# A change to a kernel

A Trainium2 kernel in raw Bass. Each change is traced through the code before it is run; then its result is given, and at the end why.

## The inputs

The reference program's inputs, by name, type and shape:

~~~text
x: float32 [16, 32, 512]
ctx_4096: float32 [16, 512, 512]
L0_xattn_W_lin1: float32 [64, 256]
L0_xattn_b_lin1: float32 [64]
L0_xattn_W_lin2: float32 [64, 256]
L0_xattn_b_lin2: float32 [64]
L0_xattn_W_conv1: float32 [32, 64]
L0_xattn_W_conv2: float32 [64, 64]
L0_xattn_W_conv3: float32 [32, 128]
L0_attn_bv_q: float32 [4, 128]
L0_attn_bv_k: float32 [4, 128]
L0_attn_bv_v: float32 [4, 128]
L0_ffn_gate_w: float32 [8, 512]
L0_ffn_base_w: float32 [512, 512]
L0_ffn_base_b: float32 [512]
L0_ffn_lora_A: float32 [8, 16, 512]
L0_ffn_lora_B: float32 [8, 512, 16]
L1_xattn_Wq: float32 [512, 4096]
L1_xattn_Wk: float32 [512, 1024]
L1_xattn_Wv: float32 [512, 1024]
L1_xattn_Wo: float32 [4096, 512]
L1_xattn_q_norm_w: float32 [128]
L1_xattn_k_norm_w: float32 [128]
L1_attn_w_down: float32 [128, 512]
L1_attn_b_down: float32 [128]
L1_attn_w_up: float32 [512, 128]
L1_attn_b_up: float32 [512]
L1_attn_gate1: float32 []
L1_attn_hy_in_w: float32 [552, 128]
L1_attn_hy_conv_w: float32 [288, 1, 7]
L1_attn_hy_conv_b: float32 [288]
L1_attn_hy_dt_bias: float32 [4]
L1_attn_hy_A_log: float32 [4]
L1_attn_hy_D: float32 [4]
L1_attn_hy_fcD_w: float32 [4, 256]
L1_attn_hy_norm_w: float32 [256]
L1_attn_hy_out_w: float32 [128, 256]
L1_ffn_weight: float32 [512, 512]
L1_ffn_lora_A: float32 [8, 512, 16]
L1_ffn_lora_B: float32 [8, 16, 512]
L1_ffn_gw1: float32 [32, 512]
L1_ffn_gb1: float32 [32]
L1_ffn_ln_gamma: float32 [32]
L1_ffn_ln_beta: float32 [32]
L1_ffn_gw2: float32 [8, 32]
L1_ffn_gb2: float32 [8]
~~~

## The kernel

This version passes the check below. Parts that the changes do not touch are left out, as marked.

~~~python
from contextlib import ExitStack
import numpy as np
import concourse.bass as bass
from concourse import mybir
F32 = mybir.dt.float32
F16 = mybir.dt.float16
BF16 = mybir.dt.bfloat16
I32 = mybir.dt.int32
U32 = mybir.dt.uint32
ALU = mybir.AluOpType
ACT = mybir.ActivationFunctionType
AX = mybir.AxisListType
P = 128
LAT, TOK, DIM = 16, 32, 512
ROWS = LAT * TOK
NT = ROWS // P
# ... lines 17 to 19 left out
METHODS = 4
KNN = 10
C_IN = 32
HEADS = 4
HD = 32
NS = 2
PAIRS = 2
U_ALL = 43
BATCH_U = (8, 8, 8, 8, 8, 3)
U_MAX = 8
# ... lines 30 to 35 stand in the diff
HEAD_POINTS = KNN // 2
EXTRA = TAIL + HEAD_POINTS * KNN
BIG = float(2 ** 20)
OUTS = (32, 64)
INV_SQRT_HD = float(1.0 / np.sqrt(np.float32(HD)))
def chain(eng, sem):
    count = [0]
    def link(ins):
        count[0] += 1
        ins.then_inc(sem, 1)
        eng.wait_ge(sem, count[0])
# ... lines 47 to 49 left out
def semaphores(nc, stack, stage, names):
    return named({n: stack.enter_context(nc.semaphore(f"{stage}_{n}")) for n in names.split()})
def tensors(nc, stack, stage, specs):
    return {n: stack.enter_context(nc.sbuf_tensor(f"{stage}_{n}", shape, dt)) for n, shape, dt in specs}
def release(nc, s):
    numbers = sorted(sem.num for sem in s.all.values())
    first = numbers[0]
    for n, after in zip(numbers, numbers[1:] + [None]):
# ... lines 58 to 61 left out
def custom(ap, offset, dims):
    return bass.AP(ap.tensor, ap.offset + offset, [list(ap.ap[0])] + dims)
def load_constants(nc, g, d):
    with ExitStack() as st:
        s = semaphores(nc, st, "const", "loaded step")
        tgt_f = st.enter_context(nc.sbuf_tensor("tgt_f", [P, DIM + EXTRA], F32))
        msk_f = st.enter_context(nc.sbuf_tensor("msk_f", [P, HD], F32))
        with nc.Block() as block:
            @block.sync
            def _(sp):
# ... lines 72 to 77 stand in the diff
                    sp.dma_start(g.x[:, t, :], d.x[t * P:(t + 1) * P, :]).then_inc(s.loaded, 16)
# ... lines 79 to 85 stand in the diff
                dve.tensor_copy(g.mask[:, :, :],
                                msk_f[:, None, :].broadcast_to([P, 2 * U_MAX, HD])).then_inc(s.step, 1)
        release(nc, s)
def layernorm_and_turn(nc, g, name):
    with ExitStack() as st:
        s = semaphores(nc, st, name, "step var root rstd normed turned copied")
# ... lines 92 to 94 left out
        rstd = st.enter_context(nc.sbuf_tensor(f"{name}_rstd", [P, NT], F32))
        with nc.Block() as block:
            @block.vector
            def _(dve):
                for t in range(NT):
                    dve.bn_stats(stats[:, t, :], g.x[:, t, :]).then_inc(s.step, 1)
                for t in range(NT):
                    dve.wait_ge(s.step, t + 1)
                    dve.bn_aggr(mv[:, t, :], stats[:, t, :]).then_inc(s.var, 1)
                dve.wait_ge(s.root, 1)
                dve.wait_ge(s.var, NT)
                dve.reciprocal(rstd[:, :], root[:, :]).then_inc(s.rstd, 1)
                dve.wait_ge(s.rstd, 1)
                for t in range(NT):
                    dve.tensor_scalar(g.xn[:, t, :], g.x[:, t, :], mv[:, t, 0:1], rstd[:, t:t + 1],
                                      ALU.subtract, ALU.mult).then_inc(s.normed, 1)
            @block.scalar
            def _(act):
                act.wait_ge(s.var, NT)
                act.activation(root[:, :], mv[:, :, 1], ACT.Sqrt, bias=g.eps[:, 0:1]).then_inc(s.root, 1)
                for t in range(NT):
                    act.wait_ge(s.turned, t + 1)
# ... lines 117 to 119 left out
            def _(pe):
                for t in range(NT):
                    pe.wait_ge(s.normed, t + 1)
# ... lines 123 to 125 left out
                    ins.then_inc(s.turned, 1)
        release(nc, s)
def curve_keys(nc, g, d):
    B, N8, NC8 = LAT, 8, DIM // 8
    with ExitStack() as st:
        def sb(name, shape, dt):
            return st.enter_context(nc.sbuf_tensor(name, shape, dt))
        s = semaphores(nc, st, "keys", "loaded step stored quantised reloaded keyed written back turned")
        co = sb("co", [B, 3, DIM], F32)
        lo = sb("c_lo", [B, 3], F32)
        hi = sb("c_hi", [B, 3], F32)
# ... lines 137 to 142 left out
        X = sb("hX", [P, 3, METHODS, NC8], I32)
# ... lines 144 to 146 left out
        S = sb("hS", [P, 3, METHODS, NC8], I32)
# ... lines 148 to 152 left out
        rows = sb("krows", [LAT * METHODS, 2, DIM], F32)
        with nc.Block() as block:
            @block.sync
            def _(sp):
# ... lines 157 to 159 left out
                sp.dma_start(d.q_scratch, qi[:, :, :]).then_inc(s.stored, 16)
                sp.wait_ge(s.stored, 16)
# ... lines 162 to 171 left out
                sp.dma_start(rows[:, 0, :], d.keys_hi.rearrange("b m n -> (b m) n")).then_inc(s.back, 16)
                sp.dma_start(rows[:, 1, :], d.keys_lo.rearrange("b m n -> (b m) n")).then_inc(s.back, 16)
            @block.vector
            def _(dve):
# ... lines 176 to 212 left out
                for bit in range(BITS - 1, 0, -1):
                    low = (1 << bit) - 1
# ... lines 215 to 250 left out
            def _(pe):
                pe.wait_ge(s.back, 32)
                n = LAT * METHODS
                for half in range(2):
                    for c in range(NCH):
                        ins = pe.transpose(g.ps[:, half, c * n:(c + 1) * n], rows[:, half, c * P:(c + 1) * P],
                                           g.ident[0:n, 0:n])
                ins.then_inc(s.turned, 1)
            @block.scalar
            def _(act):
                n = LAT * METHODS
                act.wait_ge(s.turned, 1)
                act.copy(g.key_hi[:, :, :], g.ps[:, 0, 0:NCH * n].rearrange("p (c n) -> p c n", c=NCH))
                act.mul(g.key_lo[:, :, :], g.ps[:, 1, 0:NCH * n].rearrange("p (c n) -> p c n", c=NCH), -1.0)
        release(nc, s)
# ... lines 266 to 277 stand in the diff
                for l in range(2):
                    sp.dma_start(lin[l], d.all[f"lin{l}"]).then_inc(s.loaded, 16)
                    sp.dma_start(conv[l], d.all[f"conv{l}"]).then_inc(s.loaded, 16)
                    sp.dma_start(bias[l], d.all[f"lbias{l}"]).then_inc(s.loaded, 16)
# ... lines 282 to 285 left out
            def _(pool):
                for t in zeroed[4:]:
                    pool.memset(flat(t), 0.0).then_inc(s.zeroed, 1)
# ... lines 289 to 299 left out
            def _(dve):
                link = chain(dve, s.step)
                for t in zeroed[0:4]:
                    dve.memset(flat(t), 0.0).then_inc(s.zeroed, 1)
                dve.wait_ge(s.multiplied, 1)
                dve.wait_ge(s.zeroed, len(zeroed))
                for l in range(2):
# ... lines 307 to 309 left out
                    for h in range(HEADS):
                        at = (h * o) % P
                        link(dve.tensor_copy(cf[l][:, h, at:at + o], g.ps[:, 2 * l, 0:o]))
                    whole, parts = flat(cf[l]), w.wcen[l]
                    for p in range(3):
                        link(dve.tensor_copy(flat(parts[:, p]), whole))
                        if p < 2:
                            link(dve.tensor_tensor(whole, whole, flat(parts[:, p]), ALU.subtract))
        release(nc, s)
def flat(t):
    ap = t if isinstance(t, bass.AP) else t[tuple([slice(None)] * len(t.shape))]
    names = "abcdef"[:len(ap.shape) - 1]
    return ap if len(names) == 1 else ap.rearrange(f"p {' '.join(names)} -> p ({' '.join(names)})")
def graph_layers(nc, g, d):
    with ExitStack() as st:
        w = named(tensors(nc, st, "a", (
# ... lines 326 to 332 stand in the diff
            ("perm", [P, NS, METHODS, NCH, DIM + EXTRA], BF16),
            ("row_hi", [P, 2, METHODS, DIM], F32), ("row_lo", [P, 2, METHODS, DIM], F32),
# ... lines 335 to 345 stand in the diff
            ("dev", [P, 2, 2], F32), ("var", [P, 1], F32), ("rstd", [P, 1], F32), ("half", [P, 1], F32),
            ("peak", [P, 2, 2, 3 * (U_ALL + 1)], F32), ("f", [P, 2, P], F32),
            ("o32", [32, 2, DIM], F32), ("st3", [32, 6], F32), ("mv3", [32, 2], F32), ("r3", [32, 1], F32))))
        w.wnei = [st.enter_context(nc.sbuf_tensor(f"a_wnei{l}", [P, OUTS[l]], F32)) for l in range(2)]
        w.wcen = [st.enter_context(nc.sbuf_tensor(f"a_wcen{l}", [P, 3, 4, P], BF16)) for l in range(2)]
        graph_weights(nc, g, d, w)
        s = semaphores(nc, st, "rank", "rows0 rows1 keyb step above ranked perm")
        with nc.Block() as block:
# ... lines 354 to 368 left out
            def _(act):
                for x in range(NS):
                    keys_there(act, s, x)
# ... lines 372 to 379 stand in the diff
def load_rows(sp, d, w, s, b, n):
    sem = (s.rows0, s.rows1)[n % 2]
    sp.dma_start(w.row_hi[:, n % 2], bcast_rows(d.keys_hi, b)).then_inc(sem, 16)
    sp.dma_start(w.row_lo[:, n % 2], bcast_rows(d.keys_lo, b)).then_inc(sem, 16)
def key_columns(dve, g, w, s, b, n):
    columns = bass.ds(b * METHODS, METHODS)
    dve.tensor_scalar(w.key_b[:, 0, :, :], g.key_hi[:, :, columns], -1.0, None, ALU.mult).then_inc(s.keyb, 1)
    dve.tensor_copy(w.key_b[:, 1, :, :], g.key_lo[:, :, columns]).then_inc(s.keyb, 1)
    keys_there(dve, s, n)
def keys_there(eng, s, n):
    eng.wait_ge(s.keyb, 2 * n + 2)
    eng.wait_ge((s.rows0, s.rows1)[n % 2], 32 * (n // 2 + 1))
def compare_high(act, w, s, i, n):
    m, c = i // NCH, i % NCH
    count = n * METHODS * NCH + i
    if count >= 3:
        act.wait_ge(s.ranked, count - 2)
    act.activation(w.above[:, count % 3, :], w.row_hi[:, n % 2, m, :], ACT.Identity,
                   bias=w.key_b[:, 0, c, m:m + 1]).then_inc(s.above, 1)
def count_below(dve, w, s, i, n):
    m, c = i // NCH, i % NCH
    count = n * METHODS * NCH + i
    dve.wait_ge(s.above, count + 1)
    dve.scalar_tensor_tensor(w.less[:, count % 3, :], w.above[:, count % 3, :], w.key_b[:, 1, c, m:m + 1],
                             w.row_lo[:, n % 2, m, :], ALU.subtract, ALU.is_lt,
                             accum_out=w.rank[:, n % NS, i:i + 1]).then_inc(s.ranked, 1)
def place(dve, g, w, s, x, i, n):
    m, c = i // NCH, i % NCH
    dve.wait_ge(s.ranked, n * METHODS * NCH + i + 1)
    dve.tensor_scalar(w.perm[:, x, m, c, :], g.targets[:, :], w.rank[:, n % NS, i:i + 1], None,
                      ALU.is_equal).then_inc(s.perm, 1)
def graph_rows(nc, g, d, w, s, it, first=False):
    runs = 2 * NS * PAIRS
    NQ = runs * NB
    steps = NQ + 5
    quarter = U_MAX // 2
    halves = [(q, h) for q in range(NQ) for h in range(2) if BATCH_U[q % NB] > quarter * h]
    upto = [sum(x[0] < q for x in halves) for q in range(NQ + 1)]
    def layer(r):
        return r // NS % 2
    def group(r):
# ... lines 421 to 430 left out
    def cols(q, h):
        nu = BATCH_U[q % NB]
        return range(quarter * h, min(quarter * (h + 1), nu))
    with nc.Block() as block:
        @block.sync
        def _(sp):
            def store_rows(sp, j):
                sp.wait_ge(s.out, j + 1)
                sp.dma_start(d.xatt[bass.ds(it * (NS * PAIRS * TOK) + j * TOK, TOK), :],
                             w.o32[:, 1, :]).then_inc(s.stored, 16)
                sp.wait_ge(s.stored, 16 * (j + 1))
            for j in () if first else range(NS * PAIRS):
                if j >= 2:
                    sp.wait_ge(s.ranked, METHODS * NCH * (j - 1))
# ... lines 445 to 450 left out
        def _(pool):
            link = chain(pool, s.pstep)
            def differences(q):
                r, k = divmod(q, NB)
                l, x = layer(r), r % NS
                nu, at = BATCH_U[k], 3 * U_MAX * k
                if k == 0:
                    if made(r):
                        pool.wait_ge(s.sorted, made(r))
                if q >= 2:
                    pool.wait_ge(s.scored, q - 1)
# ... lines 462 to 473 left out
                ins.then_inc(s.x16, 1)
# ... lines 475 to 477 left out
            for step in range(steps):
                r, k, done, last = at_step(step)
                ahead = step + 1 < NQ
                if ahead and k < NB - 1:
                    differences(step + 1)
                if k == 3 and done is not None:
                    pool.wait_ge(s.var, variances(done))
                    pool.tensor_tensor(w.rstd[:, :], w.var[:, :], w.half[:, :], ALU.pow).then_inc(s.rstd, 1)
# ... lines 486 to 496 stand in the diff
        def _(act):
            def keep_gathered(r):
                l, x = layer(r), r % NS
                act.wait_ge(s.gathered, made(r))
                act.copy(w.sorted[:, r % 2, F_LEFT:F_LEFT + DIM], g.ps[:, 0, :])
                act.copy(w.sorted[:, r % 2, F_LEFT + DIM:F_LEFT + DIM + TAIL], g.ps[:, 6, 0:TAIL])
# ... lines 503 to 517 stand in the diff
                    for m in range(METHODS):
                        dst = custom(w.spread[:, p], m * P + m * 8, [[METHODS * P, NCH], [32, HEADS], [1, 8]])
                        src = custom(w.parts[:, p], 0, [[C_IN, NCH], [8, HEADS], [1, 8]])
                        ins = act.copy(dst, src)
                ins.then_inc(s.spread, 1)
            if first:
                spread(0)
                keep_gathered(0)
# ... lines 526 to 532 stand in the diff
                    if step >= 3:
# ... lines 534 to 557 stand in the diff
            def bank7():
                if writes[0]:
                    pe.wait_ge(s.b7r, writes[0])
                writes[0] += 1
            fences = [0]
            def fenced(ins):
                fences[0] += 1
                ins.then_inc(s.rows_of, 1)
            def fence(i):
                pe.wait_ge(s.rows_of, fences[0] - 1 + i)
            def gather(r):
                l, x = layer(r), r % NS
                pe.wait_ge(s.spread, made(r))
# ... lines 571 to 577 stand in the diff
                    for bank, a, n in ((0, 0, DIM), (6, DIM, EXTRA)):
                        pe.matmul(g.ps[:, bank, 0:n], w.spread[:, p, c, m, :], w.perm[:, x, m, c, a:a + n],
                                  start=(i == 0), stop=(i == len(order) - 1))
                order = [(p, m) for p in range(3) for m in range(METHODS)]
                for c in range(NCH):
                    for i, (p, m) in enumerate(order):
                        ins = pe.matmul(g.ps[:, 1, c * P:(c + 1) * P], w.spread[:, p, c, m, :], g.identb[:, :],
                                        start=(i == 0), stop=(i == len(order) - 1))
                ins.then_inc(s.gathered, 1)
            def centre_term(r):
                l = layer(r)
                if made(r):
                    pe.wait_ge(s.sorted, made(r))
# ... lines 591 to 598 left out
                ins.then_inc(s.b7w, 1)
            def turn(q):
                k = q % NB
                pe.wait_ge(s.x16, q + 1)
                if q:
                    pe.wait_ge(s.xT, q)
                if k == 0 and made(q // NB):
                    pe.wait_ge(s.sorted, made(q // NB))
                for u in range(BATCH_U[k]):
                    ins = pe.transpose(g.ps[:, 6, :].bitcast(F16)[:, P * u:P * (u + 1)], flat(w.x16[:, q % 2, u]),
                                       g.ident16[:, :])
# ... lines 610 to 616 stand in the diff
                              skip_group_check=True)
                nu = BATCH_U[q % NB]
                for h in range(HEADS):
                    if h >= 2:
                        fence(h - 2)
                    for u in range(nu):
                        at = (h // 2 * U_MAX + u) * HD
                        for c in range(4):
                            v = w.x16[HD * h:HD * (h + 1), q % 2, u, c, :]
                            ins = pe.matmul(g.ps[HD * c:HD * (c + 1), base + h % 2, at:at + HD], v, v,
# ... lines 627 to 629 left out
                ins.then_inc(s.scored, 1)
            def attention(q, h):
                if not 0 <= q < NQ or (q, h) not in halves:
                    return
# ... lines 634 to 642 stand in the diff
                        fence(c - 2)
# ... lines 644 to 653 stand in the diff
                ins.then_inc(s.part, 1)
            def outputs(q):
# ... lines 656 to 662 stand in the diff
                    row = c * o % P
                    at = c * o // P * 256
                    ins = pe.matmul(g.ps[row:row + o, 7, at:at + nu * HD], w.wnei[l][:, :],
                                    flat(w.att[:, q % 2, c % 2 * 2 + c // 2, 0:nu, :]), start=True, stop=True, skip_group_check=True)
                ins.then_inc(s.b7w, 1)
            def average(l, src):
# ... lines 669 to 672 left out
                ins.then_inc(s.b7w, 1)
            def turn_features(r):
                pe.wait_ge(s.f, r + 1)
                bank7()
                pe.transpose(g.ps[:, 7, 0:P], w.f[:, 0, :], g.ident[:, :]).then_inc(s.b7w, 1)
            def convolve(r):
# ... lines 679 to 684 left out
                for half in range(2):
                    for c in range(2):
                        at = P * (2 * half + c)
                        ins = pe.matmul(out[:, at:at + P], w.w3c[:, c, :], w.f[:, half, :], start=False,
                                        stop=(half == 1 and c == 1), skip_group_check=True)
                ins.then_inc(s.b7w, 1)
# ... lines 691 to 693 left out
            for step in range(steps):
                r, k, done, last = at_step(step)
# ... lines 696 to 699 left out
                if k == 3 and done is not None:
                    pe.wait_ge(s.moments, done + 1)
# ... lines 702 to 713 left out
                if k == 3 and done is not None:
                    pe.wait_ge(s.dev, done + 1)
# ... lines 716 to 719 left out
        def _(dve):
            link = chain(dve, s.dstep)
            reads = [0]
            def bank7():
                reads[0] += 1
                dve.wait_ge(s.b7w, reads[0])
            def features(r):
                at = ((it * (NS * PAIRS) + group(r)) & (LAT - 1)) * C_IN
                link(dve.tensor_copy(w.fn[:, r % NS, :, :], g.xnT[:, :, bass.ds(at, C_IN)]))
            def split(r):
                if made(r) > 1:
                    dve.wait_ge(s.spread, made(r) - 1)
                src = w.fn[:, r % NS]
                for p in range(3):
                    ins = dve.tensor_copy(flat(w.parts[:, p]), flat(src))
                    if p == 2:
                        ins.then_inc(s.parts, 1)
                        return
# ... lines 738 to 773 stand in the diff
                r, k = divmod(q, NB)
                l, nu = layer(r), BATCH_U[k]
                bank7()
                for half in range(l + 1):
                    ins = dve.tensor_tensor(
                        custom(w.h[:, half], 0, [[BLK, nu], [KNN, 3], [1, KNN]]),
                        custom(g.ps[:, 7, :], 256 * half, [[HD, nu], [KNN, 3], [1, KNN]]),
                        custom(w.cterm[:, r % 2, half], 3 * U_MAX * k, [[3, nu], [1, 3], [0, KNN]]), ALU.add)
                    if half < l:
                        link(ins)
                ins.then_inc(s.b7r, 1)
                dve.wait_ge(s.b7r, reads[0])
# ... lines 786 to 790 left out
            def moments(r):
# ... lines 792 to 796 left out
                ins.then_inc(s.moments, 1)
                dve.wait_ge(s.moments, r + 1)
            def deviations(r):
                l = layer(r)
                bank7()
                dve.tensor_copy(w.mean[:, :], g.ps[:, 7, 0:1]).then_inc(s.b7r, 1)
                dve.wait_ge(s.b7r, reads[0])
                link(dve.tensor_scalar(w.dev[:, 0:l + 1, 0], w.mv[:, 0:l + 1, 0], w.mean[:, 0:1], None, ALU.subtract))
                link(dve.tensor_tensor(w.dev[:, 0:l + 1, 0], w.dev[:, 0:l + 1, 0], w.dev[:, 0:l + 1, 0], ALU.mult))
                dve.tensor_tensor(w.dev[:, 0:l + 1, 1], w.dev[:, 0:l + 1, 0], w.mv[:, 0:l + 1, 1],
                                  ALU.add).then_inc(s.dev, 1)
            def variance(r):
                bank7()
                dve.tensor_scalar(w.var[:, :], g.ps[:, 7, 0:1], LN_EPS, None, ALU.add).then_inc(s.b7r, 1)
                dve.wait_ge(s.b7r, reads[0])
                dve.sem_inc(s.var)
            def normalise_features(r):
# ... lines 814 to 818 left out
                dve.wait_ge(s.rstd, variances(r))
                link(dve.tensor_scalar(f, f, w.rstd[:, 0:1], None, ALU.mult))
                dve.scalar_tensor_tensor(flat(f), flat(f), 0.2, flat(f), ALU.mult, ALU.max).then_inc(s.f, 1)
            def keep_rows():
# ... lines 823 to 825 left out
                dve.tensor_scalar(w.mv3[:, 1:2], w.mv3[:, 1:2], LN_EPS, None, ALU.add).then_inc(s.var, 1)
                dve.tensor_scalar(w.o32[:, 0, :], g.ps[0:32, 7, :], w.mv3[:, 0:1], None,
                                  ALU.subtract).then_inc(s.b7r, 1)
                dve.wait_ge(s.b7r, reads[0])
            def finish_rows(r):
                j = group(r)
                dve.wait_ge(s.rstd, variances(r) + 1)
                link(dve.tensor_scalar(w.o32[:, 0, :], w.o32[:, 0, :], w.r3[:, 0:1], None, ALU.mult))
                if j:
                    dve.wait_ge(s.stored, 16 * j)
                dve.scalar_tensor_tensor(w.o32[:, 1, :], w.o32[:, 0, :], 0.2, w.o32[:, 0, :], ALU.mult,
                                         ALU.max).then_inc(s.out, 1)
            if first:
                features(0)
                split(0)
# ... lines 841 to 847 stand in the diff
                    deviations(done)
                if k == 4 and done is not None:
                    if not layer(done):
                        bank7()
                        dve.tensor_copy(flat(w.fn[:, done % NS]), g.ps[:, 7, 0:P]).then_inc(s.b7r, 1)
                        dve.wait_ge(s.b7r, reads[0])
                    else:
                        keep_rows()
                if k == 0 and r < runs:
                    if not layer(r):
                        b = it * (NS * PAIRS) + NS + group(r)
                        key_columns(dve, g, w, s, b & (LAT - 1), group(r))
                    bank7()
                    l = layer(r)
                    dve.tensor_copy(w.cterm[:, r % 2, 0:l + 1, 0:P + 1],
                                    g.ps[:, 7, :].rearrange("p (a n) -> p a n", a=2)[:, 0:l + 1, 0:P + 1])\
                       .then_inc(s.b7r, 1)
                if k == 4 and r < runs:
                    if not layer(r + 1):
# ... lines 867 to 874 stand in the diff
                    normalise(step)
                keep_outputs(step - 3)
                if k == 2 and done is not None:
                    moments(done)
# ... lines 879 to 882 left out
                if r < runs:
                    for i in chunks(k):
                        if layer(r):
# ... lines 886 to 893 stand in the diff
def add_point_attention(nc, g, d):
    with ExitStack() as st:
        s = semaphores(nc, st, "addp", "loaded added")
        y = st.enter_context(nc.sbuf_tensor("addp_y", [P, NT, DIM], F32))
        with nc.Block() as block:
# ... lines 899 to 903 left out
            def _(dve):
                dve.wait_ge(s.loaded, 16 * NT)
                dve.tensor_tensor(flat(g.x), flat(g.x), flat(y), ALU.add).then_inc(s.added, 1)
        release(nc, s)
def bound_attention(nc, g, d):
    with ExitStack() as st:
        def sb(name, shape, dt=F32):
            return st.enter_context(nc.sbuf_tensor("ba_" + name, shape, dt))
        s = semaphores(nc, st, "ba", "loaded step signs bound turned query values scored gate masked mixed added")
# ... lines 913 to 923 left out
        with nc.Block() as block:
# ... lines 925 to 930 left out
            def _(act):
                act.wait_ge(s.loaded, 48)
                act.sign(sgn[:, :, :], vec[:, :, :]).then_inc(s.signs, 1)
                for t in range(NT):
                    act.wait_ge(s.scored, t + 1)
# ... lines 936 to 938 left out
            def _(pe):
# ... lines 940 to 944 left out
                ins.then_inc(s.turned, 1)
                for t in range(NT):
# ... lines 947 to 950 left out
                    ins.then_inc(s.scored, 1)
# ... lines 952 to 961 left out
            def _(dve):
# ... lines 963 to 973 left out
                dve.tensor_tensor(vec[:, :, :], sgn[:, :, :], vec[:, :, :], ALU.add).then_inc(s.bound, 1)
                dve.wait_ge(s.turned, 1)
# ... lines 976 to 991 left out
def experts(nc, g, d, name, hidden, scale, capacity):
    G = hidden or EXPERTS
    n_rows = 4 if hidden else 1
    with ExitStack() as st:
        def sb(nm, shape, dt=F32):
            return st.enter_context(nc.sbuf_tensor(f"{name}_{nm}", shape, dt))
# ... lines 998 to 1005 left out
        low = sb("low", [P, NT, P])
# ... lines 1007 to 1147 left out
Q_HEADS, KV_HEADS, GROUP = 32, 8, 4
CTX = 512
# ... lines 1150 to 1152 left out
AT_B = 4
ATT_SCALE = float(P) ** -0.5
def cross_attention(nc, g, d):
    with ExitStack() as st:
        def sb(name, shape, dt=F32):
            return st.enter_context(nc.sbuf_tensor("ca_" + name, shape, dt))
# ... lines 1159 to 1174 left out
def split_product(pe, out, lhs, rhs):
    last = len(lhs) - 1
# ... lines 1177 to 1179 left out
        ins = pe.matmul(out, lhs[c][1], rhs[c][0], start=False, stop=(c == last))
    return ins
def project_latents(nc, g, d, w, st):
    def sb(name, shape, dt=F32):
        return st.enter_context(nc.sbuf_tensor("pl_" + name, shape, dt))
# ... lines 1185 to 1190 left out
    x16 = sb("x16", [P, 2, NCH, ROWS], F16)
    s_q, s_v = (s.q0, s.q1), (s.vst0, s.vst1)
    n_kv = KV_HEADS + NT * 2
    with nc.Block() as block:
# ... lines 1195 to 1212 left out
        def _(pool):
# ... lines 1214 to 1218 left out
            for weights in (w.wk, w.wv):
                for c in range(NCH):
                    part = parts_of(weights[:, c, :])
# ... lines 1222 to 1298 left out
def attend(nc, g, d, w, st):
    def sb(name, shape, dt=F32):
        return st.enter_context(nc.sbuf_tensor("at_" + name, shape, dt))
    s = semaphores(nc, st, "at", "ctx hi split vl0 vl1 step qb kl klsq k kc sq ms msl root rootl v vc s scaled nmax "
                   "expd norm prob turned pt mixed ot")
    NB, HALF = CTX // P, KV_HEADS // 2
    t = named({})
    t.ctx = g.xn
    t.parts = [flat(x).bitcast(F16).rearrange("p (c a n) -> p c a n", c=NCH, a=2)
               for x in (g.xnT, sb("ctx", [P, NCH, CTX]))]
# ... lines 1309 to 1323 left out
    def split_chunk(pool, b, n, c):
        pool.wait_ge(s.ctx, 16 * n)
        part = t.parts[b % 2]
# ... lines 1327 to 1340 left out
    with nc.Fori(0, LAT // AT_B) as it:
        with nc.Block() as block:
            @block.sync
            def _(sp):
                def load_context(b):
                    if b >= 2:
                        sp.wait_ge(s.split, NCH * (b - 1))
                    group = (it * AT_B + b) & (LAT - 1)
# ... lines 1349 to 1351 left out
                for b in range(AT_B):
                    for half in range(2):
                        if b:
                            sp.wait_ge(s.mixed, KV_HEADS * (b - 1) + HALF * (half + 1))
                        cols = slice(half * 512, (half + 1) * 512)
# ... lines 1357 to 1361 left out
            def _(pool):
                def own_keys(b):
                    at = bass.ds(it * (AT_B * TOK) + b * TOK, TOK)
# ... lines 1365 to 1586 left out
def hydra(nc, g, d):
    with ExitStack() as st:
        def sb(name, shape, dt=F32):
            return st.enter_context(nc.sbuf_tensor("hy_" + name, shape, dt))
# ... lines 1591 to 1611 left out
        w.sp = sb("sp", [P, 4, NT * 2 * NHH])
        w.dA = sb("dA", [P, NT, 2 * NHH])
        w.spread = sb("spread", [P, NT, 2, NHH, SEQ])
# ... lines 1615 to 1684 left out
def hydra_pass(nc, g, w, name, src):
    with ExitStack() as st:
# ... lines 1687 to 1689 left out
        with nc.Block() as block:
# ... lines 1691 to 1760 left out
            def _(dve):
                link = chain(dve, s.step)
                n8 = 2 * NHH
                rows = [w.sp[:, i, :] for i in range(4)]
# ... lines 1765 to 1791 left out
                ins.then_inc(s.spread, 1)
# ... lines 1793 to 1813 left out
                dve.tensor_tensor(w.Gm[:, :, :], g.ps[:, 2, :].rearrange("p (t n) -> p t n", t=NT),
                                  w.same[:, None, :].broadcast_to([P, NT, P]), ALU.mult).then_inc(s.masked, 1)
# ... lines 1816 to 1838 left out
                dve.tensor_reduce(w.ms[:, :], w.y2[:, :, :], AX.X, ALU.add).then_inc(s.ms, 1)
# ... lines 1840 to 1844 left out
def store_result(nc, g, d):
    with ExitStack() as st:
        s = semaphores(nc, st, "fin", "stored")
        with nc.Block() as block:
            @block.sync
            def _(sp):
                for t in range(NT):
                    sp.dma_start(d.out[t * P:(t + 1) * P, :], g.x[:, t, :]).then_inc(s.stored, 16)
                sp.wait_ge(s.stored, 16 * NT)
# ... lines 1854 to 1860 left out
def program(nc, d):
    with ExitStack() as st:
        shared = tensors(nc, st, "g", (("x", [P, NT, DIM], F32), ("xn", [P, NT, DIM], F32), ("xnT", [P, NCH, ROWS], F32),
                                ("ident", [P, P], F32), ("identb", [P, P], BF16), ("eps", [P, 1], F32)))
# ... lines 1865 to 1871 stand in the diff
            load_constants(nc, g, d)
            layernorm_and_turn(nc, g, "ln0")
            curve_keys(nc, g, d)
            graph_layers(nc, g, d)
# ... lines 1876 to 1888 left out
def _layout(i):
# ... lines 1890 to 1895 left out
    for n in range(HEAD_POINTS):
        t += [min(j, n + KNN // 2) for j in range(KNN)]
    out["targets"] = np.array(t, f)
# ... lines 1899 to 1904 stand in the diff
    for l, (perm, name) in enumerate((([2, 0, 3, 1], "1"), ([1, 3, 0, 2], "2"))):
        place = [perm.index(m) for m in range(METHODS)]
        lin = np.asarray(i[f"L0_xattn_W_lin{name}"]).reshape(64, 2, HEADS, 8, METHODS)
# ... lines 1908 to 1912 left out
    for name, at in (("w3a", 0), ("w3b", 32)):
# ... lines 1914 to 1987 left out
~~~

## The check

Each version is built for the chip and then run in the instruction-level simulator with its race detector on. The run must end, and the outputs must be finite and agree with the reference within bounds. A version can fail by a data race, a semaphore race, a deadlock, NaN or inf, wrong values, a read of memory that it has not written, or a refusal by the build. The simulator fills memory that was never written with NaN and refuses most reads of bytes that still belong to an earlier tile.

## Change 1, to the kernel above

~~~diff
--- before.py
+++ after.py
@@ -30,6 +30,7 @@
 NB = len(BATCH_U)
 SC = HEADS * U_MAX * HD
 BLK = 3 * KNN
+SLOTS = HEADS * U_MAX
 F_LEFT = KNN // 2
 F_COLS = F_LEFT + DIM + 8
 TAIL = KNN // 2 - 1
@@ -72,6 +73,7 @@
                 sp.dma_start(g.ident[:, :], d.ident).then_inc(s.loaded, 16)
                 sp.dma_start(tgt_f[:, :], d.targets.partition_broadcast(P)).then_inc(s.loaded, 16)
                 sp.dma_start(msk_f[:, :], d.pointmask).then_inc(s.loaded, 16)
+                sp.dma_start(g.own[:, :], d.own).then_inc(s.loaded, 16)
                 sp.dma_start(g.avg1[:, :], d.avg1).then_inc(s.loaded, 16)
                 sp.dma_start(g.avg2[:, :], d.avg2).then_inc(s.loaded, 16)
                 for t in range(NT):
@@ -79,7 +81,7 @@
             @block.vector
             def _(dve):
                 dve.memset(g.eps[:, :], LN_EPS).then_inc(s.step, 1)
-                dve.wait_ge(s.loaded, 16 * (5 + NT))
+                dve.wait_ge(s.loaded, 16 * (6 + NT))
                 dve.tensor_copy(g.identb[:, :], g.ident[:, :]).then_inc(s.step, 1)
                 dve.tensor_copy(g.ident16[:, :], g.ident[:, :]).then_inc(s.step, 1)
                 dve.tensor_copy(g.targets[:, :], tgt_f[:, :]).then_inc(s.step, 1)
@@ -266,12 +268,12 @@
 def graph_weights(nc, g, d, w):
     with ExitStack() as st:
         s = semaphores(nc, st, "gw", "loaded step zeroed multiplied split")
-        e, rows = flat(w.e), flat(w.row_hi)
+        e, rows = flat(w.fullT), flat(w.row_hi)
         lin = [e[0:64, 256 * l:256 * (l + 1)].rearrange("p (a n) -> p a n", a=2) for l in range(2)]
         conv = [e[0:64, 512 + P * l:512 + P * (l + 1)] for l in range(2)]
         bias = [e[0:64, 768 + l:769 + l] for l in range(2)]
         cf = [rows[:, 512 * l:512 * (l + 1)].rearrange("p (c o) -> p c o", c=4) for l in range(2)]
-        zeroed = (cf[0], cf[1], w.spread, w.x16, w.sorted, w.centre, w.centre16, w.xT)
+        zeroed = (cf[0], cf[1], w.spread, w.x16, w.sorted, w.centre, w.centre16, w.xT, w.full)
         with nc.Block() as block:
             @block.sync
             def _(sp):
@@ -326,7 +328,7 @@
             ("w3a", [P, 32], F32), ("w3b", [P, 32], F32), ("w3c", [P, 2, 32], F32), ("bias", [P, 2], F32),
             ("spread", [P, 3, NCH, METHODS, P], BF16),
             ("x16", [P, 2, U_MAX, 4, HD], F16),
-            ("xT", [P, 3, U_MAX, P], F16),
+            ("xT", [P, 3, U_MAX, P], F32),
             ("sorted", [P, 2, F_COLS], F32),
             ("first", [P, 2, HEAD_POINTS, KNN], F32),
             ("centre", [P, 2, NS, DIM + 8], F32), ("centre16", [P, 2, DIM + 8], F16),
@@ -335,11 +337,10 @@
             ("key_b", [P, 2, NCH, METHODS], F32), ("above", [P, 3, DIM], F32), ("less", [P, 3, DIM], BF16),
             ("rank", [P, NS, METHODS * NCH], F32),
             ("fn", [P, NS, NCH, C_IN], F32), ("rest", [P, NCH, C_IN], F32), ("parts", [P, 3, NCH, C_IN], BF16),
-            ("e", [P, 2, SC], F32),
-            ("pair", [P, 2, SC], F32), ("pairT", [P, 2, SC], F32),
-            ("rmax", [P, 2, SC // HD], F32), ("rsum", [P, 2, SC // HD], F32),
+            ("e", [P, 2, SLOTS, KNN], F32),
+            ("full", [P, 2, SC], F32), ("fullT", [P, 2, SC], F32),
+            ("rmax", [P, 2, SLOTS], F32), ("rsum", [P, 2, SLOTS], F32), ("rown", [P, 2, SLOTS, 3], F32),
             ("att", [P, 2, 4, U_MAX, HD], F32),
-            ("low", [P, 2, 4, U_MAX // 2, HD], F32),
             ("cterm", [P, 2, 2, 132], F32),
             ("h", [P, 2, U_MAX * BLK], F32),
             ("stats", [P, 2, 2, NB, 6], F32), ("mv", [P, 2, 2], F32), ("mean", [P, 1], F32), ("meanb", [P, 1], F32),
@@ -372,8 +373,8 @@
                     for i in range(METHODS * NCH):
                         compare_high(act, w, s, i, x)
         release(nc, s)
-        s = semaphores(nc, st, "graph", "gathered sorted x16 turned xT scored shifted exped normed hi lo attn part lows "
-                       "summed b7w b7r moments dev var rstd f parts spread rows_of dstep pstep rows0 rows1 keyb above ranked perm out stored")
+        s = semaphores(nc, st, "graph", "gathered sorted x16 turned xT scored packed shifted exped normed attn part "
+                       "kept b7w b7r moments dev var rstd f parts spread rows_of dstep pstep rows0 rows1 keyb above ranked perm out stored")
         graph_rows(nc, g, d, w, s, 0, first=True)
         with nc.Fori(0, LAT // (NS * PAIRS)) as it:
             graph_rows(nc, g, d, w, s, it)
@@ -486,11 +487,6 @@
                 if k == 4 and done is not None and layer(done):
                     pool.wait_ge(s.var, variances(done) + 1)
                     pool.tensor_tensor(w.r3[:, :], w.mv3[:, 1:2], w.half[0:32, :], ALU.pow).then_inc(s.rstd, 1)
-                if step < NQ:
-                    pool.wait_ge(s.hi, step + 1)
-                    pair = w.pair[:, step % 2].bitcast(F16).rearrange("p (n a) -> p n a", a=2)
-                    pool.tensor_tensor(pair[:, :, 1], w.e[:, step % 2, :], pair[:, :, 0],
-                                       ALU.subtract).then_inc(s.lo, 1)
                 if ahead and k == NB - 1:
                     differences(step + 1)
         @block.scalar
@@ -503,15 +499,16 @@
                 act.copy(flat(w.first[:, r % 2]), g.ps[:, 6, TAIL:EXTRA])
                 act.copy(w.centre16[:, r % 2, 0:DIM], g.ps[:, 1, :])
                 act.copy(w.centre[:, l, x, 0:DIM], g.ps[:, 1, :]).then_inc(s.sorted, 1)
-            def keep_low(q, h):
+            def keep_mixed(q, h):
                 if not 0 <= q < NQ or (q, h) not in halves:
                     return
-                i, n = halves.index((q, h)), len(cols(q, h))
+                i, us = halves.index((q, h)), cols(q, h)
                 act.wait_ge(s.part, i + 1)
-                if i >= 2:
-                    act.wait_ge(s.summed, i - 1)
-                act.copy(w.low[:, i % 2, :, 0:n, :],
-                         custom(g.ps[:, 4, :], HD, [[quarter * 2 * HD, 4], [2 * HD, n], [1, HD]])).then_inc(s.lows, 1)
+                for bank in range(2):
+                    ins = act.copy(
+                        custom(w.att[:, q % 2], (2 * bank * U_MAX + us[0]) * HD, [[U_MAX * HD, 2], [1, len(us) * HD]]),
+                        custom(g.ps[:, 4 + bank, :], 2 * (i % 2) * quarter * HD, [[quarter * HD, 2], [1, len(us) * HD]]))
+                ins.then_inc(s.kept, 1)
             def spread(r):
                 act.wait_ge(s.parts, made(r))
                 for p in range(3):
@@ -526,7 +523,7 @@
                 return
             for step in range(steps):
                 r, k, done, last = at_step(step)
-                keep_low(step - 2, 0)
+                keep_mixed(step - 2, 0)
                 if step < NQ:
                     n = BATCH_U[k] * P
                     act.wait_ge(s.turned, step + 1)
@@ -534,24 +531,21 @@
                         act.wait_ge(s.part, upto[step - 2])
                     act.copy(flat(w.xT[:, step % 3])[:, 0:n], g.ps[:, 6, :].bitcast(F16)[:, 0:n]).then_inc(s.xT, 1)
                 if not last:
-                    keep_low(step - 2, 1)
+                    keep_mixed(step - 2, 1)
                 if step < NQ:
                     act.wait_ge(s.shifted, step + 1)
-                    act.activation(w.e[:, step % 2, :], w.e[:, step % 2, :], ACT.Exp,
+                    act.activation(flat(w.e[:, step % 2]), flat(w.e[:, step % 2]), ACT.Exp,
                                    scale=INV_SQRT_HD).then_inc(s.exped, 1)
                     if not layer(r):
                         if k == 0:
                             keys_there(act, s, group(r))
                         for i in chunks(k):
                             compare_high(act, w, s, i, group(r))
-                    act.wait_ge(s.normed, step + 1)
-                    pair = w.pair[:, step % 2].bitcast(F16).rearrange("p (n a) -> p n a", a=2)
-                    act.copy(pair[:, :, 0], w.e[:, step % 2, :]).then_inc(s.hi, 1)
                 if k == 4 and r < runs:
                     spread(r + 1)
                 if last:
                     keep_gathered(r + 1)
-                    keep_low(step - 2, 1)
+                    keep_mixed(step - 2, 1)
         @block.tensor
         def _(pe):
             writes = [0]
@@ -571,7 +565,7 @@
                 if group(r) >= NS:
                     pe.wait_ge(s.perm, METHODS * NCH * (group(r) - NS + 1))
                 if r:
-                    pe.wait_ge(s.shifted, r * NB - 1)
+                    pe.wait_ge(s.packed, r * NB - 1)
                     pe.wait_ge(s.xT, r * NB)
                 order = [(p, m, c) for p in range(3) for m in range(METHODS) for c in range(NCH)]
                 for i, (p, m, c) in enumerate(order):
@@ -610,7 +604,7 @@
                 ins.then_inc(s.turned, 1)
             def scores(q):
                 if q >= 2:
-                    pe.wait_ge(s.shifted, q - 1)
+                    pe.wait_ge(s.packed, q - 1)
                 base = 2 * (q % 2)
                 for i in range(2):
                     pe.matmul(g.ps[:, base + i, :], g.identb[:, :], flat(g.mask), start=True, stop=False,
@@ -634,9 +628,8 @@
                 i = halves.index((q, h))
                 pe.wait_ge(s.attn, q + 1)
                 pe.wait_ge(s.xT, q + 1)
-                if i:
-                    pe.wait_ge(s.summed, i)
-                weights = w.pairT[:, q % 2].bitcast(F16)
+                if i >= 2:
+                    pe.wait_ge(s.kept, i - 1)
                 for c in range(4):
                     rows = slice(HD * c, HD * (c + 1))
                     if c >= 2:
@@ -644,10 +637,10 @@
                     for u in cols(q, h):
                         for a in range(HEADS):
                             group = ((a % 2) * 2 + a // 2) * U_MAX + u
-                            at = ((c // 2) * quarter + u % quarter) * 2 * HD
-                            ins = pe.matmul(g.ps[HD * a:HD * (a + 1), 4 + c % 2, at:at + 2 * HD],
+                            at = ((2 * (i % 2) + c // 2) * quarter + u % quarter) * HD
+                            ins = pe.matmul(g.ps[HD * a:HD * (a + 1), 4 + c % 2, at:at + HD],
                                             w.xT[rows, q % 3, u, HD * a:HD * (a + 1)],
-                                            custom(weights[rows], 2 * HD * group, [[1, 2], [2, HD]]),
+                                            w.fullT[rows, q % 2, HD * group:HD * (group + 1)],
                                             start=True, stop=True, skip_group_check=True)
                     if c < 2:
                         fenced(ins)
@@ -656,7 +649,7 @@
                 if not 0 <= q < NQ:
                     return
                 l, nu = layer(q // NB), BATCH_U[q % NB]
-                pe.wait_ge(s.summed, upto[q + 1])
+                pe.wait_ge(s.kept, upto[q + 1])
                 bank7()
                 for c in range(4):
                     o = OUTS[l]
@@ -738,36 +731,33 @@
                     link(ins)
                     link(dve.tensor_tensor(flat(w.rest), flat(src), flat(w.parts[:, p]), ALU.subtract))
                     src = w.rest
-            def add_parts(q, h):
-                if not 0 <= q < NQ or (q, h) not in halves:
-                    return
-                i, us = halves.index((q, h)), cols(q, h)
-                dve.wait_ge(s.lows, i + 1)
-                dve.tensor_tensor(
-                    custom(w.att[:, q % 2], us[0] * HD, [[U_MAX * HD, 4], [HD, len(us)], [1, HD]]),
-                    custom(g.ps[:, 4, :], 0, [[quarter * 2 * HD, 4], [2 * HD, len(us)], [1, HD]]),
-                    w.low[:, i % 2, :, 0:len(us), :], ALU.add).then_inc(s.summed, 1)
             def shift(q):
                 dve.wait_ge(s.scored, q + 1)
-                sc = g.ps[:, 2 * (q % 2):2 * (q % 2) + 2, :].rearrange("p a (u j) -> p (a u) j", j=HD)
-                e = w.e[:, q % 2, :].rearrange("p (u j) -> p u j", j=HD)
-                n = SC // HD
-                link(dve.tensor_reduce(w.rmax[:, q % 2, :], sc, AX.X, ALU.max))
-                dve.tensor_tensor(e, sc, w.rmax[:, q % 2, :, None].broadcast_to([P, n, HD]),
+                e = w.e[:, q % 2]
+                dve.tensor_reduce(e, custom(g.ps[:, 2 * (q % 2), :], 0, [[HD, SLOTS], [1, KNN], [KNN, 3]]),
+                                  AX.X, ALU.max).then_inc(s.packed, 1)
+                dve.wait_ge(s.packed, q + 1)
+                link(dve.tensor_reduce(w.rmax[:, q % 2, :], e, AX.X, ALU.max))
+                dve.tensor_tensor(e, e, w.rmax[:, q % 2, :, None].broadcast_to([P, SLOTS, KNN]),
                                   ALU.subtract).then_inc(s.shifted, 1)
             def normalise(q):
-                e = w.e[:, q % 2, :].rearrange("p (u j) -> p u j", j=HD)
-                n = SC // HD
+                e = w.e[:, q % 2]
                 dve.wait_ge(s.exped, q + 1)
                 link(dve.tensor_reduce(w.rsum[:, q % 2, :], e, AX.X, ALU.add))
                 link(dve.reciprocal(w.rsum[:, q % 2, :], w.rsum[:, q % 2, :]))
-                dve.tensor_tensor(e, e, w.rsum[:, q % 2, :, None].broadcast_to([P, n, HD]),
+                link(dve.tensor_tensor(w.rown[:, q % 2], w.rsum[:, q % 2, :, None].broadcast_to([P, SLOTS, 3]),
+                                       g.own[:, None, :].broadcast_to([P, SLOTS, 3]), ALU.mult))
+                dve.tensor_tensor(custom(w.full[:, q % 2], 0, [[HD, SLOTS], [KNN, 3], [1, KNN]]),
+                                  custom(e, 0, [[KNN, SLOTS], [0, 3], [1, KNN]]),
+                                  custom(w.rown[:, q % 2], 0, [[3, SLOTS], [1, 3], [0, KNN]]),
                                   ALU.mult).then_inc(s.normed, 1)
             def turn_weights(q):
                 if not 0 <= q < NQ:
                     return
-                dve.wait_ge(s.lo, q + 1)
-                dve.transpose(w.pairT[:, q % 2, :], w.pair[:, q % 2, :]).then_inc(s.attn, 1)
+                dve.wait_ge(s.normed, q + 1)
+                if q >= 2:
+                    dve.wait_ge(s.part, upto[q - 1])
+                dve.transpose(w.fullT[:, q % 2, :], w.full[:, q % 2, :]).then_inc(s.attn, 1)
             def keep_outputs(q):
                 if not 0 <= q < NQ:
                     return
@@ -841,7 +831,6 @@
                 return
             for step in range(steps):
                 r, k, done, last = at_step(step)
-                add_parts(step - 2, 0)
                 if step < NQ:
                     shift(step)
                 if k == 3 and done is not None:
@@ -867,8 +856,6 @@
                         features(r + 1)
                     split(r + 1)
                 turn_weights(step - 1)
-                if not last:
-                    add_parts(step - 2, 1)
                 if k == 3 and done is not None:
                     variance(done)
                 if step < NQ:
@@ -886,8 +873,6 @@
                             place(dve, g, w, s, r % NS, i, group(r))
                         else:
                             count_below(dve, w, s, i, group(r))
-                if last:
-                    add_parts(step - 2, 1)
     release(nc, s)
 def bcast_rows(keys, b):
     return keys[bass.ds(b, 1), :, :].rearrange("a m n -> (a m) n").partition_broadcast(P)
@@ -1865,7 +1850,7 @@
         shared["ps"] = st.enter_context(nc.psum_tensor("ps", [P, 8, 512], F32))
         with ExitStack() as sa:
             g = named(shared | tensors(nc, sa, "g", (("targets", [P, DIM + EXTRA], F16), ("mask", [P, 2 * U_MAX, HD], BF16),
-                                    ("ident16", [P, P], F16),
+                                    ("ident16", [P, P], F16), ("own", [P, 3], F32),
                                     ("avg1", [P, P], F32), ("avg2", [P, P], F32),
                                     ("key_hi", [P, NCH, LAT * METHODS], F32),
                                     ("key_lo", [P, NCH, LAT * METHODS], F32))))
@@ -1899,6 +1884,7 @@
     j = np.arange(HD) // KNN
     out["pointmask"] = np.where(j[np.arange(P) % HD][:, None] == j[None, :], 0.0, -BIG).astype(f)
     q = np.arange(P)
+    out["own"] = (j[q % HD][:, None] == np.arange(3)[None, :]).astype(f)
     out["avg1"] = (0.25 * (q[:, None] % 32 == q[None, :] % 32)).astype(f)
     out["avg2"] = (0.25 * (q[:, None] % 64 == q[None, :] % 64)).astype(f)
     out["nidx"] = ((q % 8)[:, None] * 64 + np.arange(64)[None, :]).astype(np.int32)
~~~

### Trace

1. Hunks in order.
- `SLOTS = HEADS * U_MAX` = 32.
- New load of `g.own`; the wait becomes 16*(6+NT).
- Weight staging moves to `w.fullT`; `w.full` joins `zeroed`.
- `xT` becomes F32, `e` becomes [P,2,32,10], `full`/`fullT` replace `pair`/`pairT`, `rown` is added and `low` removed.
- Semaphores `packed` and `kept` are added; `hi lo lows summed` go.
- Pool's subtraction goes. ACT's `keep_low` becomes `keep_mixed`, and its high-half copy goes.
- PE: `gather` and `scores` wait on `packed`. `attention` waits on `kept`, writes banks 4 and 5 with a column half chosen by i%2, and uses fp32 operands. `outputs` waits on `kept`.
- DVE: `add_parts` goes, and `shift`, `normalise` and `turn_weights` are rewritten.
- Host: `out["own"]`.

2. Constants. The printed loads before the x loop are ident, targets, pointmask, own, avg1 and avg2: 6 loads, then NT. The wait 16*(6+NT) matches. `own` is [P,3] on both sides, and no engine touches it before the block ends.

3. Space per partition. `xT` gains 3072*2 = 6144 B and `e` loses 8192-2560 = 5632 B. `rown` adds 768 B, `low` frees 4096 B and `own` adds 12 B. The net is a shrink of 2804 B, so space is no concern.

4. Staging. `flat(w.fullT)` has 2048 columns, and the staging uses at most 770 on 64 partitions. Later, `transpose` rewrites the whole of `fullT[:, q%2]` before `attention` reads it. `w.full` has only columns 0..29 of each 32 written by `normalise`. Columns 30 and 31 come from `pool.memset(flat(t), 0.0)`, since index 8 falls in `zeroed[4:]`, and `dve.wait_ge(s.zeroed, len(zeroed))` counts it. No NaN reaches the transpose.

5. Values in `shift`. Scores are at bank base+h%2, slot h//2*8+u. The custom pattern [[32,32],[1,10],[10,3]] covers 1024 columns over both banks and takes the max over the three blocks. The mask leaves a row's own block at 0 and the others at -2^20, so the max picks the own block. Rows 30 and 31 of a group see only masked blocks. They stay finite, since subtracting `rmax` gives values at or below 0 and the sum is at least 1. Slots u >= nu hold the mask matmul's values, so they are finite too. The input has three free dimensions and the reduction is innermost. One PSUM input on VectorE is legal.

6. `normalise`. `rown[slot,b] = own[b]/sum`, and `full[slot, 10b+k] = e[k]*rown[b]`. For a query in block b this is the softmax in its own block and zero elsewhere. Rows 30 and 31 have own = 0 because j = 3. `rsum` and `rown` are each followed by `link`, which supplies the same-engine wait that the Trainium skill's vector page requires.

7. Reuse of `e` and `full`. Take q=5: `shift(5)` writes e[1], last read by `normalise(3)`. `turn_weights(3)` waited `normed` >= 4 earlier on the DVE, which closes it. `full[1]` was last read by `transpose(3)` in step 4. `normalise(5)` comes after linked DVE operations of step 4, on a FIFO queue. `fullT[1]` is read by `attention(3)`, and `turn_weights(5)` waits `part >= upto[4]`, all halves through batch 3. That guard is exact.

8. Score banks. `scores(q)` waits `packed >= q-1`, so the reduction of batch q-2 has read its two banks. Later DVE operations use only `e`, so the earlier release is sound. For `gather(1)`, `packed >= 5` covers batch 4 in banks 0 and 1.

9. Attention shapes. The weights are `w.xT[rows, q%3, u, 32a:32a+32]` fp32 and the moving operand is `fullT` fp32, 32 columns. Both start at partition 32c. Group ((a%2)*2+a//2)*8+u matches the score slots. Output columns are ((2*(i%2)+c//2)*4+u%4)*32. With i even they span 0..255, with i odd 256..511, all inside one bank. Rows tiles c and c+2 share a bank and `fence(c-2)` separates them.

10. `keep_mixed`. The source offset 256*(i%2) with step 128 over c//2 agrees with step 9. The destination (2*bank*8+us[0])*32 with step 256 matches the `c%2*2 + c//2` that `outputs` reads. For k=5, nu=3 and only h=0 exists: 96 columns are copied and `0:nu` is read. No stale data appears.

11. `att` reuse. ACT writes att[q%2] after `part` of attention(q). Is `outputs(q-2)` ahead of that on the PE? The DVE takes outputs(step-3) in step q+1, but the PE loop lines are left out. If the PE follows that pacing, its program-order completion covers the read.

12. Cycles. In step 10, DVE `turn_weights(9)` waits for the parts of batches up to 7. ACT waits for the parts of batch 8, which need attn 9 from `turn_weights(8)` in DVE step 9. `attention` half i waits `kept` i-1, from the ACT copy of half i-2. At a last step ACT does `keep_gathered` before the second half, but that half's matmuls need only older copies. No cycle shows in the printed lines.

13. Banks 4 and 5 again: can the PE write while ACT reads? Take i=2 (batch 1, h=0), raising `part` to 3. ACT then runs `act.copy(... g.ps[:, 4 + bank, :], 0 ...)` over columns 0..255 on all partitions. For i=3 the PE waits `attn >= 2` and `xT >= 2`, both already met by the same batch's first half, and `if i >= 2: pe.wait_ge(s.kept, i - 1)`, that is `kept >= 2`. That covers halves 0 and 1, not half 2. So the matmuls of half 3 may write columns 256..511 of bank 4 while ACT still reads columns 0..255 of it, in the same four quadrants.

14. Does disjointness of bytes help? The Trainium skill's PSUM page says it does not: two engines in one bank and quadrant collide even at disjoint columns. The old `if i: pe.wait_ge(s.summed, i)` held each half until the previous one was consumed, and it went with the removed block. Could another wait close it? `turn(q)` waits `xT >= q`, and xT(step) follows `keep_mixed(step-2, 0)` on ACT. Only turn(step+1) between the two halves would serve, and turn(step) would not. `outputs` waits all `kept` of its batch, which may order one batch against the next but not the two halves of one. The PE's call order is left out, so nothing printed closes the pair.

15. Weighing. Values, shapes, space, initial data and slot reuse hold. The one open fault is the bank overlap between the PE's half i and ACT's copy of half i-1, timing-dependent and subject to an unseen call order. The forecast is a PSUM bank conflict reported as a race. If the version passes instead, the riskiest access is that same bank 4/5 write, byte-safe through `kept >= i-1`.

Verdict before the run: it fails with a data race (chance of passing: 50 in 100).

### Result

The version failed with a data race.

~~~text
PsumBankConflict: PSUM bank conflict (core 0): PE WRITE(ps) and the earlier Activation READ(ps) both use PSUM bank 4, partitions 0-31, and nothing orders them: the earlier instruction is Activation instruction #65 and engine PE is only synchronized with Activation instructions through #61.
Prior Instruction I-1704 : ACT TensorCopy wait:S[graph_part]>=1 out=[dt.float32@a_att_set:[[2048, 128], [256, 2], [1, 128]]] in=[dt.float32@ps_set+2048:[[4096, 128], [1, 256]]] 
Current Instruction I-2984 :  PE Matmult wait:S[graph_xT]>=1 out=[dt.float32@ps_set+2304:[[4096, 32], [1, 32]]] in=[dt.float32@a_fullT_set+128:[[2048, 32], [1, 32]], dt.float32@a_xT_set+512:[[3072, 32], [1, 32]]] start_tensor_calc=True stop_tensor_calc=True tile_size=(32, 32) tile_position=(0, 0) 
~~~

## Trying a fix

Step 13 found it; the message shows its earliest case. `ps_set+2304` with `a_fullT_set+128` is half 1 (u=4, a=0, c=0); Activation's `ps_set+2048` read under `graph_part>=1` is half 0's copy. `if i >= 2` gives half 1 no `kept` wait; half i needs `kept >= i`.

~~~diff
--- before.py
+++ after.py
@@ -629,6 +629,6 @@
                 pe.wait_ge(s.attn, q + 1)
                 pe.wait_ge(s.xT, q + 1)
-                if i >= 2:
-                    pe.wait_ge(s.kept, i - 1)
+                if i:
+                    pe.wait_ge(s.kept, i)
                 for c in range(4):
                     rows = slice(HD * c, HD * (c + 1))
~~~

`kept >= i` puts every copy through half i-1, in banks 4 and 5, before half i's first matmul, and also separates row tiles of neighbouring halves. The new risk is a cycle, but `keep_mixed` stands where `keep_low` stood and the old `summed >= i` wait already needed those copies. `turn_weights` waits only for older parts. The unseen PE order leaves some doubt about `att` reuse, and the fp32 values are untested; both weigh little. Chance of passing: 84 in 100.

The patched version passed the check.

The pass confirms the missing order between a half's matmuls and the previous half's copy, and that the stricter wait closes no cycle in the simulator; nothing was run on a chip. The patch cures the fault. It gives up the overlap of half i's matmuls with the copy of half i-1, so the alternating column halves in `at` and in the copy's source now serve no purpose. That the wait also separates row tiles follows from the code; no message showed that hazard.

## Why change 1 failed

The deciding rule is in the message and in the Trainium skill's PSUM page: two engines on one bank and quadrant must be ordered, even at disjoint columns. Before the change, `if i:` with `pe.wait_ge(s.summed, i)` gave that order from half 1 on.

A chip could be harmed: where the accesses overlap in time, the page gives `PSUM_COLLISION` and mostly wrong data for the reader.

The trace in hindsight. Steps 13 and 14 decided it. The reported pair is i = 1 against i = 0, two halves (one batch) earlier than the traced i = 3 against i = 2, where even the weak `kept` wait is skipped.

Step 14 is false in "Only turn(step+1) between the two halves would serve". `gather(r)` waits `xT >= r * NB` when `r` is not 0, and ACT raises that count in the last step of the run before, after `keep_mixed(step - 2, 0)`, so that wait, too, would order the copy if the call falls between the halves of that step's batch.

Step 9 set `fence(c-2)` between row tiles c and c+2 of one half, but did not ask about the next half: its c = 0 shares bank 4 with the previous half's c = 2, and queue order alone does not separate two row tiles. In the patched version `kept >= i` needs `part >= i`, which orders them.

Steps 11, 12 and 14 leaned on the left-out PE call order. The result settles that doubt for halves 0 and 1: nothing unseen orders them. Step 3's net of -2804 B recounts correctly. Step 5 is loose in "covers 1024 columns": `[[HD, SLOTS], [1, KNN], [KNN, 3]]` reads 32 * 30 = 960 of the 1024 and skips columns 30 and 31 of each 32, which has no bearing on the failure.

To carry over. When a change double-buffers by columns inside one PSUM bank and relaxes the wait by one trip, check that a PE write and another engine's read of that bank and quadrant are still ordered, starting at the first trip that skips the wait.
